# A change to a kernel

A Trainium2 kernel in Tile for eight cores. Each change is traced through the code before it is run; then its result is given, and at the end why.

## The inputs

From the reference program:

~~~python
kernel_name = 'mk_decoder_preln_d1_seqx_r8_f0275c'
~~~

The reference program's inputs, by name, type and shape, before any split over the cores:

~~~text
x: bfloat16 [8, 128, 256]
fside_S2_0: bfloat16 [128]
ctx_2048: bfloat16 [8, 128, 256]
L0_attn_Wq: bfloat16 [256, 256]
L0_attn_Wk: bfloat16 [256, 64]
L0_attn_Wv: bfloat16 [256, 64]
L0_attn_Wo: bfloat16 [256, 256]
L0_xattn_k: bfloat16 [16, 256]
L0_ffn_w1: bfloat16 [1024, 256]
L0_ffn_w2: bfloat16 [1024, 256]
L0_ffn_w3: bfloat16 [256, 1024]
~~~

## The kernel

This version passes the check below.

~~~python
import numpy as np
import ml_dtypes
import concourse.bass as bass
from concourse import mybir
from concourse.replica_groups import get_cc_xor_peer_info
BF = mybir.dt.bfloat16
F32 = mybir.dt.float32
I16 = mybir.dt.int16
ALU = mybir.AluOpType
ACTF = mybir.ActivationFunctionType
AX = mybir.AxisListType
ENG = mybir.EngineType
NPBF = ml_dtypes.bfloat16
CORES = ("core_a", "core_b", "hbm")
GROUPS = [list(range(8))]
EPS = 1e-5
NEG = -30000.0
WTOT = 1024 * 256
def input_shard_spec():
    return {
        "x": (CORES, None, None),
        "ctx_2048": (CORES, None, None),
        "L0_ffn_w1": (CORES, None),
        "L0_ffn_w2": (CORES, None),
        "L0_ffn_w3": (None, CORES),
    }
def _split3(v):
    v = np.asarray(v, np.float64)
    out = []
    for _ in range(3):
        p = v.astype(NPBF)
        out.append(p)
        v = v - p.astype(np.float64)
    return out
O_IQ, O_TRI, O_CAT = 0, 128, 192
N_A = 320
O_SEL, O_GB = 0, 240
N_B = 368
def _constants():
    a = np.zeros((128, N_A), NPBF)
    b = np.zeros((128, N_B), NPBF)
    eye = np.eye(128)
    a[:, O_IQ:O_IQ + 128] = 0.25 * eye
    q = np.arange(128)
    ca = np.where(q[None, :] > q[:, None], NEG, 0.0)
    a[:, O_TRI:O_TRI + 64] = np.tile(ca[0:64, 0:64], (2, 1))
    a[:, O_CAT:O_CAT + 128] = ca.T
    p = np.arange(128)
    h2, j = p // 64, (p // 8) % 8
    for r in range(128):
        b[r, O_SEL + 112 + h2[r] * 8 + j[r]] = 1.0
    b[:, O_GB:O_GB + 128] = (p[:, None] // 8 == p[None, :] // 8)
    theta = 1.0 / np.float32(10000.0) ** (np.arange(8, dtype=np.float32) / np.float32(8))
    fr = np.outer(np.arange(128, dtype=np.float32), theta.astype(np.float32)).astype(np.float32)
    tab = np.concatenate([np.cos(fr), np.cos(fr), -np.sin(fr), np.sin(fr)], 1).astype(np.float32)
    slopes = 2.0 ** (-8.0 * np.arange(1, 17, dtype=np.float64) / 16)
    pos = np.arange(128.0)
    init = np.zeros((128, 20, 32), NPBF)
    for h in range(16):
        s3 = _split3(np.float64(slopes[h]))
        n3 = _split3(-slopes[h] * pos)
        for t in range(3):
            init[:, h, 16 + t] = np.float32(s3[t]) * 4.0
            init[:, h, 19 + t] = n3[t].astype(np.float32) * 4.0
    init[:, 16:, 16:19] = pos[:, None, None]
    init[:, 16:, 19:22] = 1.0
    return a, b, tab, init.reshape(128, 640)
def kernel(tc, ins, outs):
    with tc.manual_schedule(engines={ENG.PE, ENG.DVE, ENG.Activation, ENG.Pool, ENG.SP}):
        _body(tc, ins, outs)
def _body(tc, ins, outs):
    nc = tc.nc
    ins = {k: v[tuple(slice(None) for _ in v.shape)] for k, v in ins.items()}
    out = outs[0]
    x_d, ctx_d, skip_d, k_d = ins["x"], ins["ctx_2048"], ins["fside_S2_0"], ins["L0_xattn_k"]
    anp, bnp, tabnp, initnp = _constants()
    ca_d = nc.inline_tensor(anp, name="consts_first")
    cb_d = nc.inline_tensor(bnp, name="consts_second")
    tab_d = nc.inline_tensor(tabnp, name="rope_tables")
    init_d = nc.inline_tensor(initnp, name="qk_init")
    z_d = nc.inline_tensor(np.zeros((16, 128), NPBF), name="zero_pad")
    cr_d = nc.dram_tensor("ctx_regrouped", [16, 8, 256], BF)
    kpad_d = nc.dram_tensor("kpad", [16, 384], BF)
    V, S, T, G = nc.vector, nc.scalar, nc.tensor, nc.gpsimd
    SP = nc.sync
    with tc.sbuf_pool(name="sb", bufs=1) as sb, tc.psum_pool(name="ps", bufs=1) as psr, \
            tc.psum_pool(name="pw", bufs=1) as pw:
        def bank(i, dt=F32):
            return pw.tile([128, 512 if dt == F32 else 1024], dt, tag="b%d" % i, name="bank%d" % i)
        def new(name, shape, dt=BF):
            return sb.tile(shape, dt, name=name)
        rbank = psr.tile([128, 512], F32, name="resid")
        resid = rbank[:, 0:256]
        S.preload_act_table_set("natural_log_exp_and_others")
        xs = new("xs", [128, 256])
        eye = new("eye", [128, 128])
        ca = new("ca", [128, N_A])
        cb = new("cb", [128, N_B])
        wqkv = new("wqkv", [128, 2, 384])
        wraw = new("wraw", [128, 768])
        ctx = new("ctx", [128, 256])
        tab = new("tab", [128, 32], F32)
        skip = new("skip", [128, 1])
        wo = new("wo", [128, 2, 256])
        x1r = new("x1r", [128, 8, 256])
        toep = new("toep", [128, 16, 256])
        Ai = new("Ai", [128, 20, 32])
        Bi = new("Bi", [128, 20, 32])
        SP.dma_start(out=xs[:], in_=x_d[0])
        G.memset(eye[:], 0.0)
        G.affine_select(out=eye[:], in_=eye[:], pattern=[[-1, 128]], compare_op=ALU.not_equal, fill=1.0, base=0,
                        channel_multiplier=1)
        SP.dma_start(out=wqkv[:, :, 256:320], in_=ins["L0_attn_Wk"].rearrange("(k p) n -> p k n", p=128))
        SP.dma_start(out=ca[:], in_=ca_d[:, :])
        SP.dma_start(out=wqkv[:, :, 0:256], in_=ins["L0_attn_Wq"].rearrange("(k p) n -> p k n", p=128))
        SP.dma_start(out=Ai[:].rearrange("p h d -> p (h d)"), in_=init_d[:, :])
        SP.dma_start(out=ctx[:], in_=ctx_d[0])
        SP.dma_start(out=wraw[:, 0:256], in_=ins["L0_ffn_w1"])
        SP.dma_start(out=wraw[:, 256:512], in_=ins["L0_ffn_w2"])
        SP.dma_start(out=wraw[:, 512:768].rearrange("p (k f) -> p k f", k=2),
                     in_=ins["L0_ffn_w3"].rearrange("(k p) f -> p k f", p=128))
        wo_ap = ins["L0_attn_Wo"]
        def load_wo(e, p):
            e.dma_start(out=wo[:, p, :], in_=bass.AP(wo_ap.tensor, wo_ap.offset + p * 32 * 256,
                                                     [[64 * 256, 4], [256, 32], [1, 256]]))
        load_wo(SP, 0)
        G.dma_start(out=tab[:], in_=tab_d[:, :])
        G.dma_start(out=wqkv[:, :, 320:384], in_=ins["L0_attn_Wv"].rearrange("(k p) n -> p k n", p=128))
        G.dma_start(out=kpad_d[:, 0:128], in_=z_d[:, :])
        G.dma_start(out=kpad_d[:, 128:384], in_=k_d)
        cd, cr, kp = ctx_d[0], cr_d[:, :, :], kpad_d[:, :]
        G.dma_start(out=cr.rearrange("r a l -> a r l"), in_=cd.rearrange("(a r) l -> a r l", r=16))
        G.dma_start(out=cb[:], in_=cb_d[:, :])
        G.dma_start(out=skip[:], in_=skip_d.unsqueeze(1))
        load_wo(G, 1)
        SP.dma_start(out=toep[:], in_=bass.AP(kp.tensor, kp.offset + 1, [[1, 128], [384, 16], [1, 256]]))
        for h2 in range(2):
            src = bass.AP(cr.tensor, cr.offset + h2 * 8 * 2048, [[0, 8], [2048, 8], [1, 2048]])
            SP.dma_start(out=x1r[64 * h2:64 * h2 + 64].rearrange("p a l -> p (a l)"), in_=src)
        I_ = eye[:]
        IQ = ca[:, O_IQ:O_IQ + 128]
        wz = new("wz", [128, 256])
        V.memset(wz[:].bitcast(F32), 0.0)
        epst = new("epst", [128, 1], F32)
        V.memset(epst[:], EPS)
        leps = new("leps", [128, 1], F32)
        V.memset(leps[:], float(np.log(EPS)))
        ones = new("ones", [128, 128], F32)
        V.memset(ones[:], 1.0)
        V.memset(Bi[:].rearrange("p h d -> p (h d)").bitcast(F32), 0.0)
        vz = new("vz", [128, 2, 4, 32])
        V.memset(vz[:].rearrange("p x g d -> p (x g d)").bitcast(F32), 0.0)
        oz = new("oz", [128, 2, 32])
        V.memset(oz[:].rearrange("p x d -> p (x d)").bitcast(F32), 0.0)
        for x in range(2):
            V.memset(oz[:, x, 16 * x:16 * x + 16], 1.0)
        wmine_ = new("wmine", [128, 776], I16)
        V.memset(wmine_[:, 768:776].bitcast(F32), 0.0)
        wmine = wmine_[:].bitcast(BF)
        every = [new("every%d" % i, [128, (3, 4)[i], 256]) for i in range(2)]
        for i in range(2):
            V.memset(every[i][:].rearrange("p r f -> p (r f)").bitcast(F32), 0.0)
        def spin(b, n, cols=256):
            for _ in range(n):
                T.matmul(b[:, 0:cols], lhsT=wz[:, 0:128], rhs=wz[:, 0:cols], start=True, stop=True)
        def rev(t):
            a = t[:]
            return bass.AP(a.tensor, a.offset + 127, [list(a.ap[0]), [128, 2], [-1, 128]])
        def blk2(a):
            return a.rearrange("p (b c) -> p b c", b=2)
        def g64(t):
            return t.rearrange("p (g d) -> p g d", d=64)
        def flat(t):
            return t.rearrange("p a b -> p (a b)")
        def stats(src, n):
            st = new("st" + n, [128, 6], F32)
            mv = new("mv" + n, [128, 2], F32)
            V.bn_stats(st[:], src)
            V.bn_aggr(mv[:], st[:])
            ln = new("ln" + n, [128, 1], F32)
            r = new("r" + n, [128, 1], F32)
            S.activation(ln[:], mv[:, 1:2], ACTF.Ln, bias=epst[:])
            S.activation(r[:], ln[:], ACTF.Exp, scale=-0.5)
            return mv, r, ln
        def causal(b, o, c0=0, n=4, w=128, start=True):
            T.matmul(b[:, c0:c0 + n * w], lhsT=I_, rhs=ca[:, o:o + w].unsqueeze(1).to_broadcast([128, n, w]),
                     start=start, stop=False, skip_group_check=True)
        sB = [None] * 4
        def s_causal(h):
            sB[h] = bank((0, 1, 2, 5)[h])
            T.matmul(sB[h][:].rearrange("p (b c) -> p b c", b=4)[:, :, 64:128], lhsT=I_,
                     rhs=ca[:, O_TRI:O_TRI + 64].unsqueeze(1).to_broadcast([128, 4, 64]), start=True, stop=False,
                     skip_group_check=True)
        tB = [None] * 4
        def t_causal(h):
            causal(tB[h], O_CAT, start=(h == 0))
        dum = bank(6)
        spin(dum, 8)
        pt = [bank(4), bank(3)]
        for kb in range(2):
            T.matmul(pt[kb][:, 0:128], lhsT=xs[:, kb * 128:kb * 128 + 128], rhs=I_, start=True, stop=False)
        spin(dum, 2)
        mv1, r1, _ = stats(xs[:], "1")
        nm1 = new("nm1", [128, 1])
        V.tensor_scalar(nm1[:], mv1[:, 0:1], -1.0, None, ALU.mult)
        xnT = [new("xnT%d" % kb, [128, 128]) for kb in range(2)]
        for kb in range(2):
            T.matmul(pt[kb][:, 0:128], lhsT=nm1[:].to_broadcast([128, 128]), rhs=I_, start=False, stop=True)
            (V.tensor_copy, S.copy)[kb](xnT[kb][:], pt[kb][:, 0:128])
        for h in (1, 0):
            s_causal(h)
        tabr = new("tabr", [128, 32], F32)
        V.tensor_scalar(tabr[:], tab[:], r1[:], None, ALU.mult)
        cosT, sinT = tabr[:, 0:16], tabr[:, 16:32]
        kvv = rbank[:, 256:384]
        qk = bank(5)
        def proj(dst, lo, hi, kb, start=True):
            T.matmul(dst, lhsT=xnT[kb][:], rhs=wqkv[:, kb, lo:hi], start=(start and kb == 0), stop=(kb == 1),
                     skip_group_check=True)
        for kb in range(2):
            proj(kvv[:, 0:64], 256, 320, kb)
        for kb in range(2):
            proj(qk[:, 0:256], 0, 256, kb)
        def rope_b(h0, n, src):
            V.tensor_tensor(Bi[:, h0:h0 + n, 0:16].rearrange("p h (s d) -> p h s d", s=2),
                            bass.AP(src.tensor, src.offset + 8, [list(src.ap[0]), [16, n], [-8, 2], [1, 8]]),
                            sinT.rearrange("p (s d) -> p s d", s=2).unsqueeze(1).to_broadcast([128, n, 2, 8]), ALU.mult)
        def rope_a(h0, n, src):
            V.tensor_tensor(Ai[:, h0:h0 + n, 0:16], src.rearrange("p (h d) -> p h d", d=16),
                            cosT.unsqueeze(1).to_broadcast([128, n, 16]), ALU.mult)
        rope_b(16, 4, rbank[:, 256:320])
        rope_a(16, 4, rbank[:, 256:320])
        rope_b(0, 16, qk[:, 0:256])
        rope_a(0, 8, qk[:, 0:128])
        rope_a(8, 8, qk[:, 128:256])
        ktp = [bank(4), bank(2)]
        for src in (Bi, Ai):
            for g in range(4):
                for h in range(4):
                    T.matmul(ktp[g // 2][32 * h:32 * h + 32, g % 2 * 128:g % 2 * 128 + 128], lhsT=src[:, 16 + g, :],
                             rhs=I_, start=(src is Bi and g % 2 == 0), stop=(src is Ai and g % 2 == 1),
                             skip_group_check=True)
        kTh = [new("kT%d" % i, [128, 2, 128]) for i in range(2)]
        qTh = [new("qT%d" % i, [128, 2, 128]) for i in range(2)]
        def qT(rows, g):
            return qTh[g // 2][rows, g % 2, :]
        def kTg(rows, g):
            return kTh[g // 2][rows, g % 2, :]
        S.copy(flat(kTh[0][:]), ktp[0][:, 0:256])
        V.tensor_copy(flat(kTh[1][:]), ktp[1][:, 0:256])
        ctxr = new("ctxr", [128, 256])
        G.tensor_copy(blk2(ctxr[:]), rev(ctx))
        qtp = [bank(6), bank(3)]
        for src in (Bi, Ai):
            for g in range(4):
                T.matmul(qtp[g // 2][:, g % 2 * 128:g % 2 * 128 + 128], lhsT=flat(src[:, 4 * g:4 * g + 4, :]), rhs=IQ,
                         start=(src is Bi and g % 2 == 0), stop=(src is Ai and g % 2 == 1), skip_group_check=True)
        for kb in range(2):
            proj(kvv[:, 64:128], 320, 384, kb, False)
        s_causal(3)
        tB[0] = bank(4)
        t_causal(0)
        s_causal(2)
        V.tensor_copy(flat(qTh[0][:]), qtp[0][:, 0:256])
        S.copy(flat(qTh[1][:]), qtp[1][:, 0:256])
        def qk_s():
            for lo in (True, False):
                c0, w, qs = (320, 64, slice(0, 64)) if lo else (0, 128, slice(64, 128))
                for gp in range(2):
                    for x in range(2):
                        for h in range(4):
                            rows = slice(32 * h, 32 * h + 32)
                            T.matmul(sB[h][64 * x:64 * x + 64, c0 + gp * 128:c0 + gp * 128 + w],
                                     lhsT=qT(rows, 2 * gp + x)[:, qs], rhs=kTg(rows, 2 * gp + x)[:, 0:w], start=False,
                                     stop=(x == 1 and gp == 1 and not lo), skip_group_check=True)
        def qk_t():
            for g in range(4):
                for h in range(4):
                    rows = slice(32 * h, 32 * h + 32)
                    T.matmul(tB[h][:, g * 128:g * 128 + 128], lhsT=kTg(rows, g), rhs=qT(rows, g),
                             start=(h > 0 and g == 0), stop=False, skip_group_check=True)
        negmax = new("negmax", [128, 16])
        pT = new("pT", [128, 16, 128])
        def rowmax(h):
            for c0, lo, n0 in ((256, 64, 0), (0, 0, 8)):
                V.tensor_reduce(negmax[:, n0 + 2 * h:n0 + 2 * h + 2],
                                sB[h][:, c0:c0 + 256].rearrange("p (h k) -> p h k", h=2)[:, :, lo:128],
                                AX.X, ALU.max, negate=True)
        def sub_max(h):
            for half in range(2):
                for gp in range(2):
                    dst = tB[h][:, gp * 256:gp * 256 + 256].rearrange("p (x q) -> p x q", x=2)
                    c = 8 * half + 2 * h + gp
                    T.matmul(dst[:, :, 64 * half:64 * half + 64], lhsT=negmax[:, c:c + 1].to_broadcast([128, 128]),
                             rhs=I_.rearrange("p (x q) -> p x q", x=2), start=False, stop=(gp == 1 and half == 1),
                             skip_group_check=True)
            S.activation(flat(pT[:, h * 4:h * 4 + 4, :]), tB[h][:, :], ACTF.Exp)
        avB, smB = [None] * 2, [None] * 2
        def pv(h):
            p, x = h // 2, h % 2
            if x == 0:
                avB[p], smB[p] = bank((1, 4)[p]), bank((5, 3)[p])
            todo = [(avB[p], lambda g: vz[:, x, g, :]), (smB[p], lambda g: oz[:, x, :])]
            for dst, w in todo[::-1] if p else todo:
                for g in range(4):
                    T.matmul(dst[32 * g:32 * g + 32, 0:128], lhsT=w(g), rhs=pT[:, h * 4 + g, :], start=(x == 0),
                             stop=(x == 1), skip_group_check=True)
        onT = [new("onT%d" % p, [128, 128]) for p in range(2)]
        rec = [new("rec%d" % p, [128, 128], F32) for p in range(2)]
        lsum = new("lsum", [128, 128], F32)
        def recip(p):
            if p == 0:
                V.reciprocal(rec[p][:], smB[p][:, 0:128])
                return
            S.activation(lsum[:], smB[p][:, 0:128], ACTF.Ln)
            S.activation(rec[p][:], lsum[:], ACTF.Exp, scale=-1.0)
        def norm(p):
            V.tensor_tensor(onT[p][:], avB[p][:, 0:128], rec[p][:], ALU.mult)
        def wo_mm(p):
            T.matmul(resid, lhsT=onT[p][:], rhs=wo[:, p, :], start=False, stop=(p == 1), skip_group_check=True)
        qk_s()
        x2e = new("x2e", [128, 2, 16, 8, 8])
        skf = new("skf", [128, 1], F32)
        G.tensor_copy(skf[:], skip[:])
        xsk = new("xsk", [128, 256])
        G.tensor_scalar(xsk[:], ctxr[:], skf[:], None, ALU.mult)
        vza, vsrc = vz[:], rbank[:, 320:384]
        S.activation(bass.AP(vza.tensor, vza.offset, [list(vza.ap[0]), [144, 2], [32, 4], [1, 16]]),
                     bass.AP(vsrc.tensor, vsrc.offset, [list(vsrc.ap[0]), [0, 2], [16, 4], [1, 16]]), ACTF.Copy, scale=r1[:])
        wsum = wmine_[:].bitcast(F32)[:, 384:387]
        wabs = new("wabs", [128, 256])
        for t in range(2):
            S.activation(wabs[:], wraw[:, 256 * t:256 * t + 256], ACTF.Abs, accum_out=wsum[:, t:t + 1])
        for h in range(4):
            rowmax(h)
        V.tensor_reduce(wsum[:, 2:3], wraw[:, 512:768], AX.X, ALU.add, apply_absolute_value=True)
        tB[1:] = [bank(3), bank(6), rbank]
        qk_t()
        t_causal(1)
        t_causal(2)
        sub_max(0)
        t_causal(3)
        sub_max(1)
        sub_max(2)
        ctp = bank(0, BF)
        for b in range(2):
            T.transpose(ctp[:, b * 128:b * 128 + 128], ctxr[:, b * 128:b * 128 + 128], I_)
        sub_max(3)
        pv(0)
        pv(1)
        x2s = new("x2s", [128, 256])
        V.tensor_copy(x2s[:], ctp[:, 0:256])
        for b in range(2):
            G.tensor_copy(x2e[:, b].rearrange("p h j i -> p (h j) i"),
                          x2s[:, b * 128:b * 128 + 128].unsqueeze(2).to_broadcast([128, 128, 8]))
        recip(0)
        norm(0)
        pv(2)
        pv(3)
        wp = bank(2, BF)
        for i in range(6):
            T.transpose(wp[:, i * 128:i * 128 + 128], wraw[:, i * 128:i * 128 + 128], I_)
        recip(1)
        S.activation(wmine[:, 0:768], wp[:, 0:768], ACTF.Sign)
        seen3 = new("seen3", [128, 1], F32)
        V.tensor_copy(seen3[:], avB[1][:, 0:1])
        norm(1)
        T.matmul(resid, lhsT=I_, rhs=xs[:], start=True, stop=False, skip_group_check=True)
        dum1 = bank(0)
        spin(dum1, 3)
        for p in range(2):
            T.matmul(dum1[:, 0:32], lhsT=wz[:, 0:128], rhs=wo[:, p, 0:32], start=True, stop=True)
        wo_mm(0)
        wo_mm(1)
        wall_ = new("wall", [128, 8, 776], I16)
        wall = wall_[:].bitcast(BF)
        with tc.collective(replica_groups=GROUPS, shared_outs=[wall_[:]], sems=1) as cc:
            (recv,) = cc.sems
            inc = cc.remote_dma_broadcast_einops(wall_[:], wmine_[:], remote_sem=recv, repeat="R p f -> S p R f")
            cc.wait_inc(recv, inc, acquire=[wall_[:]])
        dum2 = bank(4)
        spin(dum2, 11)
        mv2, r2, _ = stats(resid, "2")
        def rev1(a):
            return bass.AP(a.tensor, a.offset + 127, [list(a.ap[0]), [-1, 128]])
        vc = new("vc", [128, 2, 128])
        for b in range(2):
            V.tensor_scalar(rev1(vc[:, b]), resid[:, 128 * b:128 * b + 128], mv2[:, 0:1], None, ALU.subtract)
        dr = new("dr", [128, 128])
        V.tensor_scalar(dr[:], I_, r2[:], None, ALU.mult)
        gbr = new("gbr", [128, 128])
        S.activation(gbr[:], cb[:, O_GB:O_GB + 128], ACTF.Copy, scale=r2[:])
        seen2 = new("seen2", [128, 1])
        V.tensor_copy(seen2[:], x2e[:, 1, 0, 0, 0:1])
        vT = [new("vT%d" % b, [128, 128]) for b in range(2)]
        for b in range(2):
            pt3 = bank((2, 3)[b])
            T.matmul(pt3[:, 0:128], lhsT=vc[:, b, :], rhs=dr[:], start=True, stop=True)
            (V.tensor_copy, S.copy)[b](vT[b][:], pt3[:, 0:128])
        g = new("g", [128, 256])
        G.tensor_tensor(g[:], flat(vc[:]), xsk[:], ALU.mult)
        gp = bank(4)
        T.matmul(blk2(gp[:, 0:256]), lhsT=gbr[:], rhs=rev(g), start=True, stop=True)
        gs = new("gs", [128, 256], F32)
        S.copy(gs[:], gp[:, 0:256])
        gx = new("gx", [128, 256])
        kv = new("kv", [128, 2, 16, 64])
        zz = new("zz", [128, 8, 256])
        def make_kv(h0, n, bs=(0, 1), e=V):
            for b in bs:
                e.tensor_tensor(
                    kv[:, b, h0:h0 + n, :].rearrange("p h (j i) -> p h j i", j=8),
                    x2e[:, b, h0:h0 + n],
                    vT[b][:, 8 * h0:8 * h0 + 8 * n].rearrange("p (h i) -> p h i", i=8).unsqueeze(2).to_broadcast([128, n, 8, 8]),
                    ALU.mult)
        yB = [None] * 8
        ys = [new("ys%d" % pr, [128, 256]) for pr in range(8)]
        def conv(c, banks):
            prs = (2 * c, 2 * c + 1)
            for pr, bk in zip(prs, banks):
                yB[pr] = bank(bk)
            for lo, kb in ((0, 0), (128, 1)):
                for pr in prs:
                    for h2 in range(2):
                        h = 2 * pr + h2
                        T.matmul(yB[pr][64 * h2:64 * h2 + 64, lo:256], lhsT=kv[:, kb, h, :],
                                 rhs=toep[:, h, 0:256 - lo], start=(kb == 0), stop=(kb == 1), skip_group_check=True)
        def evac(pr):
            S.copy(ys[pr][:], yB[pr][:, 0:256])
        def zmul(pr, e=V, direct=False):
            e.tensor_tensor(zz[:, pr, :], yB[pr][:, 0:256] if direct else ys[pr][:], x1r[:, pr, :], ALU.mult)
        def zsum(pr):
            c, o = pr // 2, O_SEL + 112 - 16 * (pr % 2)
            T.matmul(rbank[32 * c:32 * c + 32, 0:256], lhsT=cb[:, o:o + 32], rhs=zz[:, pr, :],
                     start=False, stop=False, skip_group_check=True)
        make_kv(12, 4, (1,), G)
        G.tensor_tensor(gx[:], gs[:], ctx[:], ALU.mult)
        make_kv(0, 4, (0,))
        make_kv(4, 4, (0,))
        make_kv(0, 4, (1,))
        conv(0, (5, 2))
        make_kv(4, 4, (1,))
        conv(1, (6, 3))
        make_kv(8, 8, (0,))
        make_kv(8, 4, (1,))
        conv(2, (0, 4))
        conv(3, (1, 2))
        for pr in (0, 1, 3, 5, 7):
            evac(pr)
        zmul(1, G)
        zmul(3, G)
        zmul(0)
        zmul(2, V, True)
        zmul(4, V, True)
        zmul(6, V, True)
        zmul(5)
        zmul(7)
        T.matmul(resid, lhsT=I_, rhs=gx[:], start=False, stop=False, skip_group_check=True)
        for pr in (0, 2, 4, 1, 6, 5, 3, 7):
            zsum(pr)
        wtot = new("wtot", [128, 3], F32)
        V.tensor_reduce(wtot[:], wall_[:].bitcast(F32)[:, :, 384:387].rearrange("p r t -> p t r"), AX.X, ALU.add)
        scp = bank(4)
        T.matmul(scp[:, 0:3], lhsT=ones[:], rhs=wtot[:], start=True, stop=True)
        dum3 = bank(5)
        spin(dum3, 18)
        sc = new("sc", [128, 3], F32)
        sc2r = new("sc2r", [128, 1], F32)
        st = new("st3", [128, 6], F32)
        mv3 = new("mv3", [128, 2], F32)
        V.bn_stats(st[:], resid)
        V.tensor_scalar(sc[:], scp[:, 0:3], 1.0 / WTOT, None, ALU.mult)
        V.bn_aggr(mv3[:], st[:])
        V.tensor_scalar(sc2r[:], sc[:, 1:2], 127.0 / EPS, 1e-30, ALU.mult, ALU.max)
        ln3 = new("ln3", [128, 1], F32)
        r3 = new("r3", [128, 1], F32)
        er = new("er", [128, 1], F32)
        S.activation(ln3[:], mv3[:, 1:2], ACTF.Ln, bias=epst[:])
        S.activation(er[:], ln3[:], ACTF.Exp, scale=0.5, bias=leps[:])
        S.activation(r3[:], ln3[:], ACTF.Exp, scale=-0.5)
        junk = new("junk", [128, 1], F32)
        S.activation(junk[:], er[:], ACTF.Silu)
        c3 = new("c3", [128, 256], F32)
        V.tensor_scalar(c3[:], resid, mv3[:, 0:1], 127.0, ALU.subtract, ALU.mult)
        am = new("am", [128, 4], F32)
        V.tensor_reduce(am[:], g64(c3[:]), AX.X, ALU.max, apply_absolute_value=True)
        s23 = new("s23", [128, 1], F32)
        G.tensor_tensor(s23[:], sc[:, 2:3], sc[:, 1:2], ALU.mult)
        sx = new("sx", [128, 4], F32)
        seen = new("seen", [128, 1], F32)
        V.tensor_copy(seen[:], er[:])
        V.tensor_scalar(sx[:], am[:], 1.0 / 127.0, er[:], ALU.mult, ALU.max)
        fx = new("fx", [128, 4], F32)
        V.reciprocal(fx[:], sx[:])
        sdx = new("sdx", [128, 4], F32)
        V.tensor_scalar(sdx[:], sx[:], r3[:], 1.0 / 127.0, ALU.mult, ALU.mult)
        qi = [new("qi%d" % b, [128, 128], I16) for b in range(2)]
        qd = [new("qd%d" % b, [128, 128]) for b in range(2)]
        qdT = [new("qdT%d" % b, [128, 128]) for b in range(2)]
        for kb in range(2):
            c, gr = slice(kb * 128, kb * 128 + 128), slice(2 * kb, 2 * kb + 2)
            V.tensor_tensor(g64(qi[kb][:]), g64(c3[:, c]), fx[:, gr].unsqueeze(2).to_broadcast([128, 2, 64]), ALU.mult)
        for kb in range(2):
            gr = slice(2 * kb, 2 * kb + 2)
            V.tensor_tensor(g64(qd[kb][:]), g64(qi[kb][:]), sdx[:, gr].unsqueeze(2).to_broadcast([128, 2, 64]), ALU.mult)
            pt4 = bank((2, 6)[kb], BF)
            T.transpose(pt4[:, 0:128], qd[kb][:], I_)
            (S.copy, V.tensor_copy)[kb](qdT[kb][:], pt4[:, 0:128])
        resB = new("resB", [128, 128], F32)
        S.copy(resB[:], rbank[:, 128:256])
        e2 = new("e2", [128, 1], F32)
        V.reciprocal(e2[:], sc2r[:])
        aB = [bank(i) for i in (0, 5, 3, 2)]
        bB = [bank(i) for i in (1, 6, 4, 0)]
        hA = new("hA", [128, 512], F32)
        hC = [new("hC%d" % i, [128, 256], F32) for i in range(2)]
        hh = [hA[:, 0:256], hA[:, 256:512], hC[0][:], hC[1][:]]
        sa = [new("sa%d" % q, [128, 256], F32) for q in range(4)]
        bs2 = new("bs2", [128, 256], F32)
        hi = [new("hi%d" % q, [128, 256], I16) for q in range(2)]
        hd = [new("hd%d" % q, [128, 256]) for q in range(2)]
        hi += [new("hi2", [128, 256], I16), [new("hi3%d" % i, [128, 128], I16) for i in range(2)]]
        hd += [new("hd2", [128, 256]), [new("hd3%d" % i, [128, 128]) for i in range(2)]]
        ah = [new("ah%d" % i, [128, 8], F32) for i in range(2)]
        sh = [new("sh%d" % i, [128, 8], F32) for i in range(2)]
        fh = [new("fh%d" % i, [128, 8], F32) for i in range(2)]
        sd = [new("sd%d" % i, [128, 8], F32) for i in range(2)]
        hqT01 = [new("hqT%d" % q, [128, 256]) for q in range(2)]
        hqT = [[t[:, 0:128], t[:, 128:256]] for t in hqT01]
        hqT += [[new("hqT%d%d" % (q, i), [128, 128])[:] for i in range(2)] for q in (2, 3)]
        for q, i in ((0, 0), (1, 0), (0, 1), (1, 1), (2, 0), (2, 1), (3, 0), (3, 1)):
            for kb in range(2):
                T.matmul((aB, bB)[i][q][:, 0:256], lhsT=qdT[kb][:],
                         rhs=wall[:, 2 * q:2 * q + 2, i * 256 + kb * 128:i * 256 + kb * 128 + 128],
                         start=(kb == 0), stop=(kb == 1))
        def silu(q):
            S.activation(sa[q][:], aB[q][:, 0:256], ACTF.Silu, scale=sc[:, 0:1])
        def gate(q):
            V.tensor_tensor(hh[q], bB[q][:, 0:256], sa[q][:], ALU.mult)
        def amax(dst, src):
            V.tensor_reduce(dst, g64(src), AX.X, ALU.max, apply_absolute_value=True)
        def scale1(i, o=0, n=8):
            V.tensor_scalar(sh[i][:, o:o + n], ah[i][:, o:o + n], 1.0 / 127.0, e2[:], ALU.mult, ALU.max)
        def scale2(i, o=0, n=8):
            V.reciprocal(fh[i][:, o:o + n], sh[i][:, o:o + n])
        def dscale(i, o=0, n=8):
            S.activation(sd[i][:, o:o + n], sh[i][:, o:o + n], ACTF.Copy, scale=s23[:])
        def grp(f, q):
            return f[:, 4 * q:4 * q + 4].unsqueeze(2).to_broadcast([128, 4, 64])
        def turn(src, dst, *to):
            hp = {}
            for i in range(len(dst)):
                bk = to[i][0]
                if bk not in hp:
                    hp[bk] = bank(bk, BF)
                T.transpose(hp[bk][:, i * 128:i * 128 + 128], src[:, i * 128:i * 128 + 128], I_)
            for i in range(len(dst)):
                (S.copy if to[i][1] is S else V.tensor_copy)(dst[i], hp[to[i][0]][:, i * 128:i * 128 + 128])
        def turn01(q, bk):
            hp = bank(bk, BF)
            for i in range(2):
                T.transpose(hp[:, i * 128:i * 128 + 128], hd[q][:, i * 128:i * 128 + 128], I_)
            S.copy(hqT01[q][:], hp[:, 0:256])
        def ffn2(q, i, last=False):
            w = wall[:, 2 * q + i, 512:768]
            T.matmul(rbank[:, 0:128], lhsT=hqT[q][i], rhs=w[:, 0:128], start=False, stop=last, skip_group_check=True)
            if yB2[0] is None:
                yB2[0] = bank(2)
            T.matmul(yB2[0][:, 0:128], lhsT=hqT[q][i], rhs=w[:, 128:256], start=(q == 0 and i == 0), stop=last)
        yB2 = [None]
        for q in range(3):
            silu(q)
        S.copy(bs2[:], bB[2][:, 0:256])
        silu(3)
        G.tensor_tensor(hC[0][:], bs2[:], sa[2][:], ALU.mult)
        gate(0)
        gate(1)
        for q in range(2):
            amax(ah[0][:, 4 * q:4 * q + 4], hh[q])
        scale1(0)
        dscale(0)
        scale2(0)
        gate(3)
        wz2 = new("wz2", [128, 2])
        G.memset(wz2[:].bitcast(F32), 0.0)
        sp = bank(1)
        for _ in range(5):
            T.matmul(sp[:, 0:256], lhsT=wz[:, 0:128], rhs=wz2[:].unsqueeze(1).to_broadcast([128, 128, 2]),
                     start=True, stop=True)
        for i in range(4):
            S.activation(hi[1][:, 64 * i:64 * i + 64], hA[:, 256 + 64 * i:320 + 64 * i], ACTF.Copy, scale=fh[0][:, 4 + i:5 + i])
        G.tensor_tensor(g64(hi[0][:]), g64(hh[0]), grp(fh[0], 0), ALU.mult)
        for q in range(2):
            G.tensor_tensor(g64(hd[q][:]), g64(hi[q][:]), grp(sd[0], q), ALU.mult)
        amax(ah[1][:, 0:4], hC[0][:])
        amax(ah[1][:, 4:8], hC[1][:])
        for o in (0, 4):
            scale1(1, o, 4)
            dscale(1, o, 4)
        for o in (0, 4):
            scale2(1, o, 4)
        turn01(0, 2)
        def half3(f, i):
            return f[1][:, 4 + 2 * i:6 + 2 * i].unsqueeze(2).to_broadcast([128, 2, 64])
        def hC3(i):
            return g64(hC[1][:, 128 * i:128 * i + 128])
        V.tensor_tensor(g64(hi[2][:]), g64(hh[2]), grp(fh[1], 0), ALU.mult)
        V.tensor_tensor(g64(hi[3][0][:]), hC3(0), half3(fh, 0), ALU.mult)
        V.tensor_tensor(g64(hd[2][:]), g64(hi[2][:]), grp(sd[1], 0), ALU.mult)
        V.tensor_tensor(g64(hd[3][0][:]), g64(hi[3][0][:]), half3(sd, 0), ALU.mult)
        G.tensor_tensor(g64(hi[3][1][:]), hC3(1), half3(fh, 1), ALU.mult)
        G.tensor_tensor(g64(hd[3][1][:]), g64(hi[3][1][:]), half3(sd, 1), ALU.mult)
        turn01(1, 5)
        for i in range(2):
            ffn2(0, i)
        turn(hd[2], hqT[2], (3, V), (1, S))
        turn(hd[3][0], hqT[3][:1], (6, V))
        ffn2(1, 0)
        turn(hd[3][1], hqT[3][1:], (4, S))
        ffn2(1, 1)
        for q, i in ((2, 0), (2, 1), (3, 0), (3, 1)):
            ffn2(q, i, q == 3 and i == 1)
        yo_ = new("yo", [128, 256])
        S.copy(yo_[:, 0:128], rbank[:, 0:128])
        V.tensor_tensor(yo_[:, 128:256], yB2[0][:, 0:128], resB[:], ALU.add)
        def route(arm, r):
            return get_cc_xor_peer_info(arm.logical - arm.logical % 8 + r, r, node_id_4=arm.node_id_4)
        first, n_of = (1, 4), (3, 4)
        SP.dma_start(out=out[0], in_=yo_[:])
        with tc.collective(replica_groups=GROUPS, shared_outs=[every[i][:] for i in range(2)], sems=2) as cc:
            for arm in tc.SwitchCoreId([ENG.Pool]):
                me = arm.logical % 8
                if me == 0:
                    cc.wait_entry_barrier(synchronizes=[every[i][:] for i in range(2)])
                    for i in range(2):
                        inc = sum(route(arm, first[i] + r).peer_dma_mask.bit_count() for r in range(n_of[i]))
                        cc.wait_inc(cc.sems[i], inc, acquire=[every[i][:]])
                else:
                    i = me // 4
                    to = route(arm, me)
                    cc.remote_dma(every[i][:, me - first[i], :], yo_[:], remote_sem=cc.sems[i], pid=to.peer_pid,
                                  routing_id=to.peer_routing_id, dma_engine_mask=to.peer_dma_mask)
        for i in range(2):
            SP.dma_start(out=out[first[i]:first[i] + n_of[i]].rearrange("r p f -> p r f"), in_=every[i][:])
~~~

## The check

Each version is built for the chip and then run in the instruction-level simulator with its race detector on. The run must end, and the outputs must be finite and agree with the reference within bounds. A version can fail by a data race, a semaphore race, a deadlock, NaN or inf, wrong values, a read of memory that it has not written, or a refusal by the build. The simulator fills memory that was never written with NaN and refuses most reads of bytes that still belong to an earlier tile. Tile gives a tile its slot at its first write; tiles of one tag take their slots in the order in which the code first writes them, while other ready work may be reordered; a deadlock over slots is found when the kernel is built.

## Change 1, to the kernel above

~~~diff
--- before.py
+++ after.py
@@ -179,8 +179,7 @@
             V.bn_aggr(mv[:], st[:])
             ln = new("ln" + n, [128, 1], F32)
             r = new("r" + n, [128, 1], F32)
-            S.activation(ln[:], mv[:, 1:2], ACTF.Ln, bias=epst[:])
-            S.activation(r[:], ln[:], ACTF.Exp, scale=-0.5)
+            G.tensor_scalar(r[:], mv[:, 1:2], EPS, -0.5, ALU.add, ALU.pow)
             return mv, r, ln
         def causal(b, o, c0=0, n=4, w=128, start=True):
             T.matmul(b[:, c0:c0 + n * w], lhsT=I_, rhs=ca[:, o:o + w].unsqueeze(1).to_broadcast([128, n, w]),
~~~

### Trace

1. The diff has one hunk, in `stats(src, n)`.
   - Removed: `S.activation(ln[:], mv[:, 1:2], ACTF.Ln, bias=epst[:])`, which wrote `ln`, and `S.activation(r[:], ln[:], ACTF.Exp, scale=-0.5)`, which wrote `r`.
   - Added: `G.tensor_scalar(r[:], mv[:, 1:2], EPS, -0.5, ALU.add, ALU.pow)`, which reads column 1 of `mv` and writes `r`.
   - Touched: SBUF tiles `mv`, `ln` and `r`, for n = "1" and "2". No PSUM bank, semaphore name, tag or shape changes.

2. Which calls run it? `mv1, r1, _ = stats(xs[:], "1")` and `mv2, r2, _ = stats(resid, "2")`. The third statistic writes `st3`, `mv3`, `ln3` and `r3` with its own lines, so it keeps the ScalarE path.

3. Does anything read the unwritten `ln`? `ln1` and `ln2` are still made by `new("ln" + n, ...)` and returned, but both callers bind them to `_`. The name `_` is used afterwards only as a loop variable, as in `for _ in range(n)`. `lsum` and `ln3` are other tiles with their own writers. A tile never written takes no slot, and with one name per tile no other tile queues behind it. No NaN bytes are read.

4. Is the value the same? Before: exp(-0.5 · ln(var + 1e-5)). Now: (var + 1e-5)^(-0.5). The order op0 = add with EPS, then op1 = pow with -0.5, makes the base the sum and the exponent -0.5. The variance from `bn_aggr` is column 1, which the old line read too; column 0 is used as the mean in `nm1` and `vc`. The base is at least about 1e-5, so pow stays finite, at most about 316. The ScalarE page's ULP budget for exp was the looser route, so no accuracy is lost.

5. Are the operands legal for Pool? `mv` and `r` come from `sb`, an SBUF pool, in F32. The Trainium skill's PSUM page bars GpSimd from PSUM. In call 2 the PSUM operand `resid` is read by `V.bn_stats(st[:], src)` on VectorE, and Pool sees only `mv2`. Shapes are [128, 1] in and out. The two scalars are immediates, as in other `tensor_scalar` lines. Is `ALU.pow` accepted on Pool? The Trainium skill does not list GpSimd ALU operations. `G.tensor_scalar(xsk[:], ctxr[:], skf[:], None, ALU.mult)` shows the instruction form on that engine, not the operator. This remains the one point no printed line proves; nothing printed refuses it either.

6. Are the bytes ordered? `V.bn_aggr(mv[:], st[:])` writes on VectorE, and Pool now reads across engines. Tile's tracking of read-after-write on tiles supplies the semaphore. Readers of `r1` are `V.tensor_scalar(tabr[:], tab[:], r1[:], ...)` and the `vz` copy on ScalarE with `scale=r1[:]`. Readers of `r2` are `dr` on VectorE and `gbr` on ScalarE. All follow the write in code order and get waits on Pool. No Pool instruction reads `r`, so the hazard between Q7 cores does not arise.

7. Can Pool's place in program order close a cycle? For "1", Pool has before it the `eye` memset and `affine_select` and its DMA issues. `cr` and `kpad` are written from DRAM inputs or `z_d`. None needs `r1`. Pool then waits for `bn_aggr`, which needs only `xs`. The next Pool work, `ctxr`, needs `ctx`. No cycle.

8. For "2", earlier Pool work includes `skf`, `xsk`, the two `x2e` copies and possibly the collective's issue and wait. `x2e` needs `x2s`, from `ctp`, which precedes any use of `r2`. The broadcast sends `wmine_`, made from `wraw` transposes, `wsum` and a memset, none of which needs `r2`. Should `cc.wait_inc` sit on Pool, `r2` waits for peers whose sends also precede their own `r2`. That delays but ends. `g` on Pool reads `vc`, which needs `mv2` only, and comes after. No cycle.

9. Are waits or constants lost with the removed lines? `epst` is still read by `S.activation(ln3[:], ...)`. The preloaded table set still serves Exp in `sub_max` and Ln in `recip`. `seen2` still reads `x2e`, and no line relied on `ln` for an order of something else: `gbr` waits for `r2` itself and `cb` for its DMA. Closed.

10. Ranking: no race, cycle, unwritten read or wrong value was found. The riskiest new access is Pool's read of `mv2[:, 1:2]`, closed by the tracked dependency on `V.bn_aggr(mv[:], st[:])`. The remaining risk is a build refusal of pow on Pool. The forecast is a pass.

Verdict before the run: it passes the check (chance of passing: 83 in 100).

### Result

The version was refused by the build.

~~~text
AssertionError: tensor_scalar on nc.gpsimd: op0=add and op1=pow must each be one of bypass, add, subtract, mult, max, min, is_equal, is_gt, is_ge, is_le, is_lt, the Pool engine's TENSOR_SCALAR op set (neuron-cc: NCC_IXCG966 "Instruction engine check failed (Pool)"; a bit-vector op pair is a Vector-engine-only form there, NCC_IBIR766). not_equal and the bit-vector ops run on nc.vector.tensor_scalar; divide, pow, mod and abs_max on neither engine's tensor_scalar
~~~

## Why change 1 failed

Another version passed the same check. Against the failing version:

~~~diff
--- before.py
+++ after.py
@@ -179,7 +179,8 @@
             V.bn_aggr(mv[:], st[:])
             ln = new("ln" + n, [128, 1], F32)
             r = new("r" + n, [128, 1], F32)
-            G.tensor_scalar(r[:], mv[:, 1:2], EPS, -0.5, ALU.add, ALU.pow)
+            S.activation(ln[:], mv[:, 1:2], ACTF.Ln, bias=epst[:])
+            S.activation(r[:], ln[:], ACTF.Exp, scale=-0.5)
             return mv, r, ln
         def causal(b, o, c0=0, n=4, w=128, start=True):
             T.matmul(b[:, c0:c0 + n * w], lhsT=I_, rhs=ca[:, o:o + w].unsqueeze(1).to_broadcast([128, n, w]),
@@ -572,13 +573,17 @@
         S.copy(bs2[:], bB[2][:, 0:256])
         silu(3)
         G.tensor_tensor(hC[0][:], bs2[:], sa[2][:], ALU.mult)
+        seen4 = new("seen4", [128, 1], F32)
+        V.tensor_copy(seen4[:], sa[0][:, 0:1])
         gate(0)
         gate(1)
         for q in range(2):
             amax(ah[0][:, 4 * q:4 * q + 4], hh[q])
-        scale1(0)
+        for o in (0, 4):
+            scale1(0, o, 4)
         dscale(0)
-        scale2(0)
+        for o in (0, 4):
+            scale2(0, o, 4)
         gate(3)
         wz2 = new("wz2", [128, 2])
         G.memset(wz2[:].bitcast(F32), 0.0)
~~~

The build stops on the one line the change added: `G.tensor_scalar(r[:], mv[:, 1:2], EPS, -0.5, ALU.add, ALU.pow)`. The message gives the rule: on nc.gpsimd both operators of a `tensor_scalar` must come from bypass, add, subtract, mult, max, min, is_equal, is_gt, is_ge, is_le and is_lt. Here `op0=add` is in that set and `op1=pow` is not. The message also says that pow is on neither engine's `tensor_scalar`, so the same pair issued through `nc.vector` is outside the rule too.

The check depends on engine and operator, not on data or schedule. The message prints no tile name; `stats(xs[:], "1")` comes first in the code, so it is likely the call that raised it. No tile, bank or semaphore takes part.

The first hunk of the repair restores `S.activation(ln[:], mv[:, 1:2], ACTF.Ln, bias=epst[:])` and `S.activation(r[:], ln[:], ACTF.Exp, scale=-0.5)`. That removes the illegal instruction rather than hiding it from the check: the inverse square root becomes exp(-0.5 · ln(var + 1e-5)) on ScalarE, and no `ALU.pow` is left in the kernel. The first hunk alone gives back the printed kernel, which passed; the second hunk, with `seen4` and the split `scale1` and `scale2` calls, contains no pow and plays no part in the refusal.

On a chip. The build refuses this version, so no program exists and nothing reaches a chip.

The trace in hindsight. Step 5 went wrong. It asked "Is `ALU.pow` accepted on Pool?", found no proof, and ended with "nothing printed refuses it either". An open legality question was thus counted toward a pass, and step 10 named it as a remaining risk yet forecast a pass.

The printed code held a strong hint, though not the rule. The kernel's `tensor_scalar` calls use only mult, max and subtract, and `ALU.pow` occurs nowhere else. Each inverse square root goes through Ln and Exp, and the table set preloaded is "natural_log_exp_and_others". A one-line pow that was allowed would make that detour needless.

Step 4 is also weak: "no accuracy is lost" compares the ScalarE exp budget with a pow whose accuracy the step does not give. Step 7 ranks `ctxr` as the next Pool work, which agrees with code order. Step 8 allows that `cc.wait_inc` may sit on Pool and delay `r2`; by default that call only declares a coming count and holds no engine, and here later accesses of `wall_` wait for it, which `r2` does not touch, so that delay does not arise. The ordering findings of steps 6 to 8 have not been tested; that version was not run.

To carry over. When a change moves arithmetic onto GpSimd `tensor_scalar`, check both operators against that engine's permitted set before ordering or values; an operator the kernel uses nowhere else, such as `ALU.pow` here, should weigh toward a refusal while its legality is unproved.
